# A change to a kernel

A Trainium2 kernel in Tile. Each change is traced through the code before it is run; then its result is given, and at the end why.

## The inputs

From the reference program:

~~~python
kernel_name = 'mk_xattn_seq_d1_seqx_r4_c4c494'
~~~

The reference program's inputs, by name, type and shape:

~~~text
x: float32 [32, 128, 512]
ctx_2048: float32 [32, 128, 512]
L0_xattn_ln1_w: float32 [512]
L0_xattn_ln1_b: float32 [512]
L0_xattn_ln2_w: float32 [512]
L0_xattn_ln2_b: float32 [512]
L0_xattn_maa_x: float32 [512]
L0_xattn_maa_w1: float32 [512, 160]
L0_xattn_maa_w2: float32 [5, 32, 512]
L0_xattn_maa_stack: float32 [5, 512]
L0_xattn_time_decay: float32 [512]
L0_xattn_decay_w1: float32 [512, 64]
L0_xattn_decay_w2: float32 [64, 512]
L0_xattn_faaaa: float32 [32, 16]
L0_xattn_Wr: float32 [512, 512]
L0_xattn_Wk: float32 [512, 512]
L0_xattn_Wv: float32 [512, 512]
L0_xattn_Wg: float32 [512, 512]
L0_xattn_Wo: float32 [512, 512]
L0_xattn_gn_w: float32 [512]
L0_xattn_gn_b: float32 [512]
L0_xattn_ffn_maa_k: float32 [512]
L0_xattn_ffn_maa_r: float32 [512]
L0_xattn_ffn_Wk: float32 [512, 512]
L0_xattn_ffn_Wr: float32 [512, 512]
L0_xattn_ffn_Wv: float32 [512, 512]
~~~

## The kernel

This version passes the check below.

~~~python
from contextlib import ExitStack
from itertools import chain
import concourse.bass as bass
import concourse.tile as tile
from concourse import mybir
from concourse.masks import make_identity
from concourse._compat import with_exitstack
F32 = mybir.dt.float32
I32 = mybir.dt.int32
AF = mybir.ActivationFunctionType
ALU = mybir.AluOpType
AX = mybir.AxisListType
P = 128
B, L, E = 32, 128, 512
H, S = 32, 16
NE = E // P
HE = P // S
GB = 4
NG = B // GB
N = GB * L
T2 = L // 2
DH = 8
NDH = S // DH
XM = 32
XD = 64
EPS = 1e-5
V_LN1W, V_LN1B, V_LN2W, V_LN2B, V_MAAX, V_MAA, V_TD, V_GNW, V_GNB, V_FK, V_FR = (
    0, 1, 2, 3, 4, 5, 10, 11, 12, 13, 14)
NV = 15
@with_exitstack
def rwkv6_block(ctx: ExitStack, tc: tile.TileContext, x, prev, s0, vecs, u, maa_w1, maa_w2,
                decay_w1, decay_w2, wr, wk, wv, wg, wo, fk, fr, fv, out):
    nc = tc.nc
    const = ctx.enter_context(tc.tile_pool(name="const", bufs=1))
    big = ctx.enter_context(tc.tile_pool(name="big", bufs=1))
    small = ctx.enter_context(tc.tile_pool(name="small", bufs=1))
    ps = ctx.enter_context(tc.tile_pool(name="ps", bufs=4, space=bass.MemoryType.PSUM))
    pacc = ctx.enter_context(tc.tile_pool(name="pacc", bufs=2, space=bass.MemoryType.PSUM))
    def load_x(g, which):
        xt = big.tile([P, GB, E], F32, tag="x", bufs=2, name=f"x{which}_{g}")
        nc.sync.dma_start(out=xt, in_=x[g * GB : (g + 1) * GB].rearrange("b t e -> t b e"))
        return xt
    def weight(ap, name):
        t = big.tile([P, NE, E], F32, tag="wt", bufs=2, name=name)
        nc.sync.dma_start(out=t, in_=ap.rearrange("(c p) o -> p c o", p=P))
        return t
    data = [dict() for _ in range(NG)]
    data[0]["x"] = load_x(0, 0)
    vec = const.tile([P, NV, NE], F32, name="vec")
    nc.sync.dma_start(out=vec, in_=vecs)
    pv = const.tile([P, 2, NE, B], F32, name="pv")
    nc.sync.dma_start(out=pv, in_=prev)
    u_sb = const.tile([P, S], F32, name="u_sb")
    for b in range(GB):
        nc.sync.dma_start(out=u_sb[b * H : (b + 1) * H, :], in_=u)
    w1_sb = const.tile([P, NE, 5 * XM], F32, name="w1_sb")
    nc.sync.dma_start(out=w1_sb, in_=maa_w1.rearrange("(c p) o -> p c o", p=P))
    w2a = const.tile([4 * XM, E], F32, name="w2a")
    nc.sync.dma_start(out=w2a, in_=maa_w2[0 : 4 * XM, :])
    w2b = const.tile([XM, E], F32, name="w2b")
    nc.sync.dma_start(out=w2b, in_=maa_w2[4 * XM : 5 * XM, :])
    dw1_sb = const.tile([P, NE, XD], F32, name="dw1_sb")
    nc.sync.dma_start(out=dw1_sb, in_=decay_w1.rearrange("(c p) o -> p c o", p=P))
    dw2_sb = const.tile([XD, E], F32, name="dw2_sb")
    nc.sync.dma_start(out=dw2_sb, in_=decay_w2)
    ident = const.tile([P, P], F32, name="ident")
    make_identity(nc, ident)
    mhalf = const.tile([P, GB], F32, name="mhalf")
    nc.gpsimd.memset(mhalf, -0.5)
    NWR = 2
    wrep = []
    for i in range(NWR):
        t = const.tile([P, DH, T2 + 1], F32, name=f"wrep{i}")
        nc.vector.memset(t[:, :, 0:1], 0.0)
        wrep.append(t)
    def rsqrt(x, name):
        y = small.tile([P, P], F32, tag="rsy", name=f"rsy_{name}")
        t = small.tile([P, P], F32, tag="rst", name=f"rst_{name}")
        nc.vector.tensor_scalar(t.bitcast(I32), x.bitcast(I32), 1, None, ALU.logical_shift_right)
        nc.vector.tensor_scalar(y.bitcast(I32), t.bitcast(I32), -1.0, float(0x5F3759DF), ALU.mult, ALU.add)
        for _ in range(3):
            nc.vector.tensor_tensor(t, y, y, ALU.mult)
            nc.vector.scalar_tensor_tensor(t, t, -0.5, x, ALU.mult, ALU.mult)
            nc.vector.scalar_tensor_tensor(y, t, 1.5, y, ALU.add, ALU.mult)
        return y
    def col(v, e):
        return vec[:, v, e : e + 1]
    def bt(ap):
        return ap.rearrange("p (b t) -> p b t", t=L)
    def layernorm_T(g, src, xh, vw, vb, which):
        stats = small.tile([P, GB, 6], F32, tag="stats", bufs=2, name=f"stats{which}_{g}")
        mv = small.tile([P, GB, 2], F32, tag="mv", bufs=2, name=f"mv{which}_{g}")
        for b in range(GB):
            nc.vector.bn_stats(stats[:, b, :], src[:, b, :])
            nc.vector.bn_aggr(mv[:, b, :], stats[:, b, :])
            if b % 2:
                yield
        rstd = small.tile([P, GB], F32, tag="rstd", bufs=2, name=f"rstd{which}_{g}")
        nc.vector.tensor_scalar(rstd, mv[:, :, 1], EPS, None, ALU.add)
        nc.gpsimd.tensor_tensor(rstd, rstd, mhalf, ALU.pow)
        nb = small.tile([P, GB], F32, tag="nb", bufs=2, name=f"nb{which}_{g}")
        nc.vector.scalar_tensor_tensor(nb, mv[:, :, 0], -1.0, rstd, ALU.mult, ALU.mult)
        for b in range(GB):
            nc.scalar.activation(xh[:, b, :], src[:, b, :], AF.Identity, bias=nb[:, b : b + 1],
                                 scale=rstd[:, b : b + 1])
        yield
        xnT = big.tile([P, NE * GB, L + 1], F32, tag="xnT", bufs=1, name=f"xnT{which}_{g}")
        nc.scalar.copy(xnT[:, :, 0].rearrange("p (e b) -> p e b", b=GB),
                       pv[:, 1 - which, :, g * GB : (g + 1) * GB])
        for e in range(NE):
            pt = ps.tile([P, N], F32, tag="ps", name=f"pt{which}_{g}_{e}")
            for b in range(GB):
                nc.tensor.transpose(pt[:, b * L : (b + 1) * L], xh[:, b, e * P : (e + 1) * P], ident)
            nc.scalar.activation(xnT[:, e * GB : (e + 1) * GB, 1 : L + 1], bt(pt), AF.Identity,
                                 bias=col(vb, e), scale=col(vw, e))
            yield
        sx = big.tile([P, NE, N], F32, tag="sx", bufs=1, name=f"sx{which}_{g}")
        nc.vector.tensor_tensor(
            sx.rearrange("p e (b t) -> p (e b) t", t=L), xnT[:, :, 0:L], xnT[:, :, 1 : L + 1], ALU.subtract)
        return xnT, sx
    def mixtile(name):
        return big.tile([P, NE, N], F32, tag="xmix", bufs=3, name=name)
    def mix(g, name, xnT, sx, v):
        o = mixtile(f"{name}_{g}")
        for e in range(NE):
            nc.vector.scalar_tensor_tensor(bt(o[:, e, :]), bt(sx[:, e, :]), col(v, e),
                                           xnT[:, e * GB : (e + 1) * GB, 1 : L + 1], ALU.mult, ALU.add)
        return o
    def project(g, name, w, xin):
        for e in range(NE):
            p = ps.tile([P, N], F32, tag="ps", name=f"{name}_{g}_{e}")
            for c in range(NE):
                nc.tensor.matmul(p, lhsT=w[:, c, e * P : (e + 1) * P], rhs=xin[:, c, :],
                                 start=(c == 0), stop=(c == NE - 1))
            yield e, p
    def to_lanes(dst, src):
        for e in range(NE):
            for b in range(GB):
                q = b * H + e * HE
                nc.sync.dma_start(out=dst[q : q + HE, :, :], in_=src[:, e, b * L : (b + 1) * L])
    def front(g, d):
        xt = d["x"]
        wkt = weight(wk, f"wk_{g}")
        xnT, sx = yield from layernorm_T(g, xt, xt, V_LN1W, V_LN1B, 0)
        yield
        xin = mix(g, "xin", xnT, sx, V_MAAX)
        pm = ps.tile([P, N], F32, tag="ps", name=f"pm_{g}")
        for c in range(NE):
            nc.tensor.matmul(pm, lhsT=w1_sb[:, c, 0 : 4 * XM], rhs=xin[:, c, :],
                             start=(c == 0), stop=(c == NE - 1))
        pm2 = ps.tile([P, N], F32, tag="ps", name=f"pm2_{g}")
        for c in range(NE):
            nc.tensor.matmul(pm2[0:XM, :], lhsT=w1_sb[:, c, 4 * XM : 5 * XM], rhs=xin[:, c, :],
                             start=(c == 0), stop=(c == NE - 1))
        yield
        tha = small.tile([4 * XM, N], F32, tag="tha", name=f"tha_{g}")
        nc.scalar.activation(tha, pm, AF.Tanh)
        thb = small.tile([XM, N], F32, tag="thb", name=f"thb_{g}")
        nc.scalar.activation(thb, pm2[0:XM, :], AF.Tanh)
        yield
        def mixed(m):
            x5 = mixtile(f"x5_{g}_{m}")
            lo, w2 = (tha[m * XM : (m + 1) * XM, :], w2a[m * XM : (m + 1) * XM, :]) if m < 4 else (thb, w2b)
            for e in range(NE):
                pp = ps.tile([P, N], F32, tag="ps", name=f"px_{g}_{m}_{e}")
                nc.tensor.matmul(pp, lhsT=w2[:, e * P : (e + 1) * P], rhs=lo, start=True, stop=True)
                nc.vector.scalar_tensor_tensor(x5[:, e, :], pp, col(V_MAA + m, e), sx[:, e, :], ALU.add, ALU.mult)
                yield
            x5v = x5.rearrange("p e (b t) -> p (e b) t", t=L)
            nc.vector.tensor_tensor(x5v, x5v, xnT[:, :, 1 : L + 1], ALU.add)
            return x5
        x5 = yield from mixed(1)
        yield
        pd = ps.tile([P, N], F32, tag="ps", name=f"pd_{g}")
        for c in range(NE):
            nc.tensor.matmul(pd[0:XD, :], lhsT=dw1_sb[:, c, :], rhs=x5[:, c, :], start=(c == 0), stop=(c == NE - 1))
        dlo = small.tile([XD, N], F32, tag="dlo", name=f"dlo_{g}")
        nc.scalar.activation(dlo, pd[0:XD, :], AF.Tanh)
        yield
        ev = mixtile(f"wT_{g}")
        for e in range(NE):
            p = ps.tile([P, N], F32, tag="ps", name=f"pw_{g}_{e}")
            nc.tensor.matmul(p, lhsT=dw2_sb[:, e * P : (e + 1) * P], rhs=dlo, start=True, stop=True)
            nc.scalar.activation(ev[:, e, :], p, AF.Exp, bias=col(V_TD, e))
            yield
        nc.scalar.activation(ev, ev, AF.Exp, scale=-1.0)
        d["w"] = big.tile([P, S, L], F32, tag="w", bufs=1, name=f"w_{g}")
        to_lanes(d["w"], ev)
        yield
        for m, name, w, nxt in ((0, "k", wkt, wv), (2, "v", None, wr), (3, "r", None, wg)):
            wt, wnext = (w or wnext), weight(nxt, f"wt{m}_{g}")
            x5 = yield from mixed(m)
            yield
            ev = mixtile(f"{name}T_{g}")
            for e, p in project(g, f"p{name}", wt, x5):
                yield
                nc.scalar.copy(ev[:, e, :], p)
                yield
            d[name] = big.tile([P, S, L], F32, tag=name, bufs=2, name=f"{name}_{g}")
            to_lanes(d[name], ev)
            yield
        x5 = yield from mixed(4)
        yield
        gate = d["gate"] = big.tile([P, NE, N], F32, tag="gate", bufs=2, name=f"gate_{g}")
        for e, p in project(g, "pg", wnext, x5):
            yield
            th = small.tile([P, N], F32, tag="th", name=f"thg_{g}_{e}")
            nc.scalar.activation(th, p, AF.Tanh, scale=0.5)
            nc.vector.scalar_tensor_tensor(gate[:, e, :], th, 1.0, p, ALU.add, ALU.mult)
            yield
    def wkv(g, d, side, total):
        r, k, v, w = d["r"], d["k"], d["v"], d["w"]
        pair = lambda ap: ap.rearrange("p c (n j) -> p c n j", j=2)
        r2, k2, v2, w2 = pair(r), pair(k), pair(v), pair(w)
        st = small.tile([P, S, S], F32, tag="st", bufs=2, name=f"st_{g}")
        nc.sync.dma_start(out=st, in_=s0[g * P : (g + 1) * P, :].rearrange("p (k d) -> p k d", d=S))
        qq = mixtile(f"rk_{g}").rearrange("p e (q t) -> p (e q) t", t=L)
        nc.vector.tensor_tensor(qq, r, k, ALU.mult)
        rk = small.tile([P, L], F32, tag="rk", name=f"rks_{g}")
        nc.vector.tensor_scalar(rk, qq[:, 0, :], u_sb[:, 0:1], None, ALU.mult)
        for q in range(1, S):
            nc.vector.scalar_tensor_tensor(rk, qq[:, q, :], u_sb[:, q : q + 1], rk, ALU.mult, ALU.add)
        pp = small.tile([P, S, T2], F32, tag="pp", name=f"pp_{g}")
        nc.vector.tensor_tensor(pp, r2[:, :, :, 1], k2[:, :, :, 0], ALU.mult)
        a10 = small.tile([P, T2], F32, tag="a10", name=f"a10_{g}")
        nc.vector.tensor_reduce(a10, pp.rearrange("p k n -> p n k"), AX.X, ALU.add)
        w01 = small.tile([P, S, T2], F32, tag="w01", name=f"w01_{g}")
        nc.vector.tensor_tensor(w01, w2[:, :, :, 0], w2[:, :, :, 1], ALU.mult)
        nc.vector.tensor_tensor(k2[:, :, :, 0], k2[:, :, :, 0], w2[:, :, :, 1], ALU.mult)
        nc.vector.tensor_tensor(r2[:, :, :, 1], r2[:, :, :, 1], w2[:, :, :, 0], ALU.mult)
        ysb = d["y"] = big.tile([P, GB * H, S], F32, tag="y", bufs=1, name=f"y_{g}")
        done, units = 0, NDH * (S + 1)
        for dh in range(NDH):
            ds = slice(dh * DH, (dh + 1) * DH)
            acc = pacc.tile([P, DH, P], F32, tag="acc", name=f"acc_{g}_{dh}")
            for q in range(S + 1):
                rm = big.tile([P, DH, L], F32, tag="rm", bufs=2, name=f"rm_{g}_{dh}_{q}")
                rm2 = pair(rm)
                if q < S:
                    wq = wrep[q % NWR]
                    nc.scalar.copy(wq[:, :, 1 : T2 + 1], w01[:, q : q + 1, :].to_broadcast([P, DH, T2]))
                    am = big.tile([P, DH, L], F32, tag="am", bufs=1, name=f"am_{g}_{dh}_{q}")
                    am2 = pair(am)
                    nc.gpsimd.tensor_tensor(am, v[:, ds, :], k[:, q : q + 1, :].to_broadcast([P, DH, L]), ALU.mult)
                    a = big.tile([P, DH, T2 + 1], F32, tag="a", bufs=2, name=f"a_{g}_{dh}_{q}")
                    nc.scalar.copy(a[:, :, 0], st[:, q, ds])
                    nc.gpsimd.tensor_tensor(a[:, :, 1 : T2 + 1], am2[:, :, :, 0], am2[:, :, :, 1], ALU.add)
                    af, wf = a.rearrange("p d n -> p (d n)"), wq.rearrange("p d n -> p (d n)")
                    nc.vector.tensor_tensor_scan(af, wf, af, 0.0, ALU.mult, ALU.add)
                    nc.vector.tensor_tensor(
                        rm2, a[:, :, 0:T2].unsqueeze(3).to_broadcast([P, DH, T2, 2]),
                        r2[:, q : q + 1, :, :].to_broadcast([P, DH, T2, 2]), ALU.mult)
                else:
                    nc.vector.tensor_tensor(rm, v[:, ds, :], rk.unsqueeze(1).to_broadcast([P, DH, L]), ALU.mult)
                    am = big.tile([P, DH, L], F32, tag="am", bufs=1, name=f"am_{g}_{dh}_{q}")
                    nc.vector.tensor_tensor(am[:, :, 0:T2], v2[:, ds, :, 0],
                                            a10.unsqueeze(1).to_broadcast([P, DH, T2]), ALU.mult)
                    nc.vector.tensor_tensor(rm2[:, :, :, 1], rm2[:, :, :, 1], am[:, :, 0:T2], ALU.add)
                for i in range(DH):
                    nc.tensor.matmul(acc[:, i, :], lhsT=rm[:, i, :], rhs=ident, is_transpose=True,
                                     start=(q == 0 and i % 4 == 0), stop=(q == S), skip_group_check=True)
                done += 1
                for _ in range(total * done // units - total * (done - 1) // units):
                    next(side, None)
            nc.scalar.copy(ysb.rearrange("p l d -> p d l")[:, ds, :], acc)
        for _ in side:
            pass
    def norm(g, d):
        y = d["y"]
        m1 = small.tile([P, P], F32, tag="m1", name=f"m1_{g}")
        nc.vector.tensor_reduce(m1, y, AX.X, ALU.add)
        nc.vector.tensor_scalar(m1, m1, 1.0 / S, None, ALU.mult)
        nc.vector.tensor_tensor(y, y, m1.unsqueeze(2).to_broadcast([P, P, S]), ALU.subtract)
        yield
        sq = mixtile(f"sq_{g}").rearrange("p e (l d) -> p (e l) d", d=S)
        nc.scalar.activation(sq, y, AF.Square)
        yield
        m2 = small.tile([P, P], F32, tag="m2", name=f"m2_{g}")
        nc.vector.tensor_reduce(m2, sq, AX.X, ALU.add)
        nc.vector.tensor_scalar(m2, m2, 1.0 / S, EPS, ALU.mult, ALU.add)
        rs = rsqrt(m2, f"gn_{g}")
        nc.vector.tensor_tensor(y, y, rs.unsqueeze(2).to_broadcast([P, P, S]), ALU.mult)
        yield
        yf = y.rearrange("p l d -> p (l d)")
        att = d["att"] = mixtile(f"att_{g}")
        for e in range(NE):
            pt = ps.tile([P, N], F32, tag="ps", name=f"pa_{g}_{e}")
            for b in range(GB):
                q = b * E + e * P
                nc.tensor.transpose(pt[:, b * L : (b + 1) * L], yf[:, q : q + P], ident)
            nc.scalar.activation(att[:, e, :], pt, AF.Identity, bias=col(V_GNB, e), scale=col(V_GNW, e))
            yield
    def back(g, d):
        wot = weight(wo, f"wo_{g}")
        x1 = load_x(g, 1)
        att, gate = d["att"], d["gate"]
        nc.vector.scalar_tensor_tensor(att, att, 0.5, gate, ALU.mult, ALU.mult)
        fkt = weight(fk, f"fk_{g}")
        yield
        for b in range(GB):
            p = ps.tile([P, E], F32, tag="ps", name=f"po_{g}_{b}")
            for c in range(NE):
                nc.tensor.matmul(p, lhsT=att[:, c, b * L : (b + 1) * L], rhs=wot[:, c, :],
                                 start=(c == 0), stop=(c == NE - 1))
            yield
            nc.vector.tensor_tensor(x1[:, b, :], p, x1[:, b, :], ALU.add)
            yield
        xh = mixtile(f"xh_{g}")
        xnT, sx = yield from layernorm_T(g, x1, xh, V_LN2W, V_LN2B, 1)
        yield
        xk = mix(g, "xk", xnT, sx, V_FK)
        frt = weight(fr, f"fr_{g}")
        yield
        kk = mixtile(f"kk_{g}")
        for e, p in project(g, "pk", fkt, xk):
            yield
            nc.scalar.activation(kk[:, e, :], p, AF.Relu)
            nc.scalar.activation(kk[:, e, :], kk[:, e, :], AF.Square)
            yield
        xr = mix(g, "xr", xnT, sx, V_FR)
        fvt = weight(fv, f"fv_{g}")
        yield
        for b in range(GB):
            p = ps.tile([P, E], F32, tag="ps", name=f"pr_{g}_{b}")
            for c in range(NE):
                nc.tensor.matmul(p, lhsT=xr[:, c, b * L : (b + 1) * L], rhs=frt[:, c, :],
                                 start=(c == 0), stop=(c == NE - 1))
            th = small.tile([P, E], F32, tag="th", name=f"thr_{g}_{b}")
            nc.scalar.activation(th, p, AF.Tanh, scale=0.5)
            yield
            p = ps.tile([P, E], F32, tag="ps", name=f"pv_{g}_{b}")
            for c in range(NE):
                nc.tensor.matmul(p, lhsT=kk[:, c, b * L : (b + 1) * L], rhs=fvt[:, c, :],
                                 start=(c == 0), stop=(c == NE - 1))
            yield
            nc.vector.scalar_tensor_tensor(th, th, 1.0, p, ALU.add, ALU.mult)
            nc.vector.scalar_tensor_tensor(x1[:, b, :], th, 0.5, x1[:, b, :], ALU.mult, ALU.add)
            nc.sync.dma_start(out=out[g * GB + b], in_=x1[:, b, :])
            yield
    n_front = 0
    for _ in front(0, data[0]):
        n_front += 1
    n_back = 45
    for g in range(NG):
        parts, total = [], 0
        if g > 0:
            parts += [norm(g - 1, data[g - 1]), back(g - 1, data[g - 1])]
            total += n_back
        if g + 1 < NG:
            def nxt(g=g):
                data[g + 1]["x"] = load_x(g + 1, 0)
                yield from front(g + 1, data[g + 1])
            parts.append(nxt())
            total += n_front
        wkv(g, data[g], chain(*parts), total)
    for _ in chain(norm(NG - 1, data[NG - 1]), back(NG - 1, data[NG - 1])):
        pass
def kernel(**inputs):
    import numpy as np
    import concourse.bacc as bacc
    from concourse.bass_utils import run_bass_kernel_spmd
    a = {n.removeprefix("L0_xattn_"): np.asarray(v) for n, v in inputs.items()}
    ctx = a["ctx_2048"]
    tiles = lambda v: v.reshape(v.shape[:-1] + (NE, P))
    vecs = np.stack([a["ln1_w"], a["ln1_b"], a["ln2_w"], a["ln2_b"], a["maa_x"], *a["maa_stack"],
                     a["time_decay"], a["gn_w"], a["gn_b"], a["ffn_maa_k"], a["ffn_maa_r"]])
    arrays = {
        "x": a["x"],
        "prev": tiles(ctx[:, 0:2, :]).transpose(3, 1, 2, 0),
        "s0": ctx[:, 2 : 2 + S, :].reshape(B * H, S * S),
        "vecs": tiles(vecs).transpose(2, 0, 1),
        "u": a["faaaa"],
        "maa_w1": a["maa_w1"],
        "maa_w2": a["maa_w2"].reshape(5 * XM, E),
        "decay_w1": a["decay_w1"],
        "decay_w2": a["decay_w2"],
    }
    for n, m in (("wr", "Wr"), ("wk", "Wk"), ("wv", "Wv"), ("wg", "Wg"), ("wo", "Wo"),
                 ("fk", "ffn_Wk"), ("fr", "ffn_Wr"), ("fv", "ffn_Wv")):
        arrays[n] = a[m].T
    arrays = {f"in_{n}": np.ascontiguousarray(v) for n, v in arrays.items()}
    nc = bacc.Bacc("TRN2", target_bir_lowering=False, num_devices=1)
    args = [nc.dram_tensor(n, v.shape, mybir.dt.from_np(v.dtype), kind="ExternalInput").ap()
            for n, v in arrays.items()]
    args.append(nc.dram_tensor("out_0", (B, L, E), F32, kind="ExternalOutput").ap())
    with tile.TileContext(nc) as tc:
        rwkv6_block(tc, *args)
    r = run_bass_kernel_spmd(nc, [arrays], core_ids=[0])
    return r.results[0]["out_0"]
~~~

## The check

Each version is built for the chip and then run in the instruction-level simulator with its race detector on. The run must end, and the outputs must be finite and agree with the reference within bounds. A version can fail by a data race, a semaphore race, a deadlock, NaN or inf, wrong values, a read of memory that it has not written, or a refusal by the build. The simulator fills memory that was never written with NaN and refuses most reads of bytes that still belong to an earlier tile. Tile gives a tile its slot at its first write; tiles of one tag take their slots in the order in which the code first writes them, while other ready work may be reordered; a deadlock over slots is found when the kernel is built.

## Change 1, to the kernel above

~~~diff
--- before.py
+++ after.py
@@ -208,26 +208,37 @@
             nc.scalar.activation(th, p, AF.Tanh, scale=0.5)
             nc.vector.scalar_tensor_tensor(gate[:, e, :], th, 1.0, p, ALU.add, ALU.mult)
             yield
-    def wkv(g, d, side, total):
-        r, k, v, w = d["r"], d["k"], d["v"], d["w"]
-        pair = lambda ap: ap.rearrange("p c (n j) -> p c n j", j=2)
-        r2, k2, v2, w2 = pair(r), pair(k), pair(v), pair(w)
+    def pair(ap):
+        return ap.rearrange("p c (n j) -> p c n j", j=2)
+    def prep(g, d):
+        r, k, w = d["r"], d["k"], d["w"]
+        r2, k2, w2 = pair(r), pair(k), pair(w)
         st = small.tile([P, S, S], F32, tag="st", bufs=2, name=f"st_{g}")
         nc.sync.dma_start(out=st, in_=s0[g * P : (g + 1) * P, :].rearrange("p (k d) -> p k d", d=S))
         qq = mixtile(f"rk_{g}").rearrange("p e (q t) -> p (e q) t", t=L)
         nc.vector.tensor_tensor(qq, r, k, ALU.mult)
-        rk = small.tile([P, L], F32, tag="rk", name=f"rks_{g}")
+        yield
+        rk = small.tile([P, L], F32, tag="rk", bufs=2, name=f"rks_{g}")
         nc.vector.tensor_scalar(rk, qq[:, 0, :], u_sb[:, 0:1], None, ALU.mult)
         for q in range(1, S):
             nc.vector.scalar_tensor_tensor(rk, qq[:, q, :], u_sb[:, q : q + 1], rk, ALU.mult, ALU.add)
+            if q % 5 == 0:
+                yield
         pp = small.tile([P, S, T2], F32, tag="pp", name=f"pp_{g}")
         nc.vector.tensor_tensor(pp, r2[:, :, :, 1], k2[:, :, :, 0], ALU.mult)
-        a10 = small.tile([P, T2], F32, tag="a10", name=f"a10_{g}")
+        a10 = small.tile([P, T2], F32, tag="a10", bufs=2, name=f"a10_{g}")
         nc.vector.tensor_reduce(a10, pp.rearrange("p k n -> p n k"), AX.X, ALU.add)
-        w01 = small.tile([P, S, T2], F32, tag="w01", name=f"w01_{g}")
+        yield
+        w01 = small.tile([P, S, T2], F32, tag="w01", bufs=2, name=f"w01_{g}")
         nc.vector.tensor_tensor(w01, w2[:, :, :, 0], w2[:, :, :, 1], ALU.mult)
         nc.vector.tensor_tensor(k2[:, :, :, 0], k2[:, :, :, 0], w2[:, :, :, 1], ALU.mult)
         nc.vector.tensor_tensor(r2[:, :, :, 1], r2[:, :, :, 1], w2[:, :, :, 0], ALU.mult)
+        d.update(st=st, rk=rk, a10=a10, w01=w01)
+        yield
+    def wkv(g, d, sides):
+        r, k, v = d["r"], d["k"], d["v"]
+        r2, v2 = pair(r), pair(v)
+        st, rk, a10, w01 = d["st"], d["rk"], d["a10"], d["w01"]
         ysb = d["y"] = big.tile([P, GB * H, S], F32, tag="y", bufs=1, name=f"y_{g}")
         done, units = 0, NDH * (S + 1)
         for dh in range(NDH):
@@ -260,11 +271,14 @@
                     nc.tensor.matmul(acc[:, i, :], lhsT=rm[:, i, :], rhs=ident, is_transpose=True,
                                      start=(q == 0 and i % 4 == 0), stop=(q == S), skip_group_check=True)
                 done += 1
-                for _ in range(total * done // units - total * (done - 1) // units):
-                    next(side, None)
+                for side, total, share in sides:
+                    upto = lambda n: min(total, int(total * n / (share * units)))
+                    for _ in range(upto(done) - upto(done - 1)):
+                        next(side, None)
             nc.scalar.copy(ysb.rearrange("p l d -> p d l")[:, ds, :], acc)
-        for _ in side:
-            pass
+        for side, _, _ in sides:
+            for _ in side:
+                pass
     def norm(g, d):
         y = d["y"]
         m1 = small.tile([P, P], F32, tag="m1", name=f"m1_{g}")
@@ -337,23 +351,24 @@
             nc.vector.scalar_tensor_tensor(x1[:, b, :], th, 0.5, x1[:, b, :], ALU.mult, ALU.add)
             nc.sync.dma_start(out=out[g * GB + b], in_=x1[:, b, :])
             yield
-    n_front = 0
-    for _ in front(0, data[0]):
-        n_front += 1
-    n_back = 45
+    def first(g):
+        if g > 0:
+            data[g]["x"] = load_x(g, 0)
+        yield from front(g, data[g])
+        yield from prep(g, data[g])
+    def last(g):
+        yield from norm(g, data[g])
+        yield from back(g, data[g])
+    n_first = sum(1 for _ in first(0))
+    n_last = 45
     for g in range(NG):
-        parts, total = [], 0
+        sides = []
         if g > 0:
-            parts += [norm(g - 1, data[g - 1]), back(g - 1, data[g - 1])]
-            total += n_back
+            sides.append((last(g - 1), n_last, 1.0))
         if g + 1 < NG:
-            def nxt(g=g):
-                data[g + 1]["x"] = load_x(g + 1, 0)
-                yield from front(g + 1, data[g + 1])
-            parts.append(nxt())
-            total += n_front
-        wkv(g, data[g], chain(*parts), total)
-    for _ in chain(norm(NG - 1, data[NG - 1]), back(NG - 1, data[NG - 1])):
+            sides.append((first(g + 1), n_first, 0.85))
+        wkv(g, data[g], sides)
+    for _ in last(NG - 1):
         pass
 def kernel(**inputs):
     import numpy as np
~~~

### Trace

1. The diff, hunk by hunk.
- `wkv` is split. `prep(g, d)` makes `st`, `qq` (tag `xmix`), `rk`, `pp`, `a10` and `w01`, scales `k` and `r` in place, and yields between parts. Tags `rk`, `a10` and `w01` go from one buffer to two. `pair` becomes a shared function.
- `wkv` takes `sides`, a list of (generator, total, share), and advances each of them in every unit.
- The driver gains `first` (load, front, prep) and `last` (norm, back). The two were chained and now run side by side, touching tags `xnT`, `sx`, `xmix`, `wt`, `x`, `th` and `ps`.

2. Names and data in `prep`. `d.update(st=st, rk=rk, a10=a10, w01=w01)` is the last work of `prep`. `first(0)` is exhausted by `sum(1 for _ in first(0))`, and `first(g + 1)` by the drain loop at the end of `wkv(g)`. The reads `d["st"], d["rk"], d["a10"], d["w01"]` in the next `wkv` therefore find written tiles. `wkv` still takes `d["v"]`, and `w` is no longer needed there. The order inside `prep` is as before: `qq` and `pp` are made before `k2` and `r2` are scaled, and `w01` reads unscaled `w2`. Values are preserved.

3. The lambda: `upto = lambda n: min(total, ...)` captures loop variables, but it is called inside the same iteration, so late binding does no harm. The float product can be off by one step, and the drain absorbs that.

4. Space, since three tags double. Bytes per partition follow.
- `const`: vec 240, pv 1024, u 64, w1 2560, w2a 2048, w2b 2048, dw1 1024, dw2 2048, ident 512, mhalf 16, two wrep 2*2080 = 4160. Sum 15744.
- `big`: x 16384, wt 16384, xnT 16*129*4 = 8256, sx 8192, xmix 3*8192 = 24576, w 8192, k, v and r 3*16384 = 49152, gate 16384, y 8192, rm 8192, am 4096, a 2*2080 = 4160. Sum 172160.
- `small` after the change: rsy 512, rst 512, stats 192, mv 64, rstd 32, nb 32, tha 2048, thb 2048, dlo 2048, th 2048, st 2048, rk 1024, pp 4096, a10 512, w01 8192, m1 512, m2 512. Sum 26432.
The total is 15744 + 172160 + 26432 = 214336.

5. Is there room for 214336? The Trainium skill's SBUF page gives 224 KiB active per partition less a 16 KiB descriptor scratch, about 208 KiB = 212992 bytes. Before the change the total was 214336 - (512 + 256 + 4096) = 209472, which fits with 3520 bytes to spare. The change adds 4864 bytes and passes the limit by 1344. Padding of small tiles could only increase it. Partition count does not help, because a tile of fewer partitions still takes its bytes on all 128. The figure on the page is written as approximate, so a small doubt remains, but the passing total lies under it and the new one over it.

6. PSUM: `ps` takes 4 banks, and `pacc` takes two tiles of 8*128*4 = 4096 bytes, which is 4 banks. All 8 are used and unchanged.

7. Side by side, can slots cycle? Count resumes. `front`: layernorm 7, then 1, pm 1, tanh 1, mixed(1) 4+1, dlo 1, ev 4, lanes 1, which is 21. Three projections of 4+1+8+1 = 14 bring 63. mixed(4) 4+1 makes 68 and gate 8 makes 76. `prep` adds 1+3+1+1 = 6, so `n_first` = 82. Units are 2*17 = 34.

8. In `wkv(0)` only `first(1)` runs, in its own order: no interleaving of two holders. In `wkv(1)`, `first(2)` advances int(82*n/28.9) and `last(0)` int(45*n/34).
- `xnT0_2` is first written on resume 4 of `first(2)`, at unit 2.
- Its last reader is the add in `mixed(4)`, resume 68, at unit 24.
- In `last(0)`, norm takes 7 resumes, back 1+8 to 16, layernorm to 19; `xnT1_0` is written on resume 20, at unit 16 (45*16/34 = 21.2; at 15 it is 19.8).
- `xk_0`, tag `xmix`, is written on resume 25, at unit 19 (25.1).

9. `xnT` has `bufs=1`, so `xnT1_0` waits for `x5_2_4`'s add to release `xnT0_2`. `x5_2_4` is an `xmix` tile whose first write comes at unit 23, after `xk_0` in code order, so it waits its turn behind `xk_0`. `xk_0` reads `xnT1_0` in `mix`. The ring is closed: `xnT1_0`, `xnT0_2`, `x5_2_4`, `xk_0`, `xnT1_0`. Reordering of other ready work cannot open it, since both tag orders are fixed. Four `pt1_0_e` tiles would moreover fill `ps` while waiting for `xnT1_0`.

10. Remaining: `y_1` is written after dh 0, unit 17, and `y_0` is last read by norm's resume 7 at unit 6, so that closes. `w` with one buffer is last read in `prep(1)`, drained before `front(2)` begins.

11. Weighing. Two faults stand: a space total 1344 bytes over the SBUF budget, and a slot ring through `xnT` and `xmix` in `wkv(1)`. Both would be met at build time. The pools need their room before tiles of the second group can be placed, so the space refusal is expected first; the deadlock would be the failure if the usable limit were larger than the page's figure. The forecast is a build refusal for lack of space, with deadlock as the close second.

Verdict before the run: the build refuses it (chance of passing: 3 in 100).

### Result

The version was refused by the build.

~~~text
ValueError: Not enough space for pool "small" with 25.875 kb per partition, max_allocated=0 in MemoryType.SB. There was 24.3125 kb per partition left
  Pool allocated at kernel.py:36
  line 402, in kernel: rwkv6_block(tc, *args)
~~~

## Trying a fix

Steps 4 and 5 found this: pool "small" needs 25.875 kb and 24.3125 kb is left, 1.5625 kb short. A dead `qq` can hold the 4 kb of `pp`, so the doubled tags stay. Step 9's ring needs the streams in turn, with `prep` kept in the second.

~~~diff
--- before.py
+++ after.py
@@ -225,5 +225,5 @@
             if q % 5 == 0:
                 yield
-        pp = small.tile([P, S, T2], F32, tag="pp", name=f"pp_{g}")
+        pp = qq[:, 0 : S // 2, :].rearrange("p q (i n) -> p (q i) n", n=T2)
         nc.vector.tensor_tensor(pp, r2[:, :, :, 1], k2[:, :, :, 0], ALU.mult)
         a10 = small.tile([P, T2], F32, tag="a10", bufs=2, name=f"a10_{g}")
@@ -363,10 +363,12 @@
     n_last = 45
     for g in range(NG):
-        sides = []
+        parts, total = [], 0
         if g > 0:
-            sides.append((last(g - 1), n_last, 1.0))
+            parts.append(last(g - 1))
+            total += n_last
         if g + 1 < NG:
-            sides.append((first(g + 1), n_first, 0.85))
-        wkv(g, data[g], sides)
+            parts.append(first(g + 1))
+            total += n_first
+        wkv(g, data[g], [(chain(*parts), total, 0.85)])
     for _ in last(NG - 1):
         pass
~~~

"small" falls to 21.875 kb, under 24.3125. `pp` is written only after every `rk` step has read `qq`. In turn, `xnT1` is dead before the next `xnT0`, three `xmix` slots suffice, and `norm` frees `y` before unit 17. The doubled `st`, `rk`, `a10` and `w01` cover `prep` beside `wkv`. The new risks are the regrouped view of `qq` and a tight slot order; both look small. Chance of passing: 90 in 100.

The patched version passed the check.

The run confirms that the build accepts the pools and the outputs agree; it was not run on a chip. The patch cures the space fault: `pp` lies in the dead `qq`, and `rk`, `a10` and `w01` stay doubled. `chain(*parts)` gives up the overlap of `last(g - 1)` with `first(g + 1)`, while `prep` still runs beside `wkv`. No run tested the patch without the `chain(*parts)` hunk, so the ring of step 9 is unproven.

## Why change 1 failed

The rule that decides is the message's: a pool that does not fit in what is left of SBUF is refused. The change adds 512 + 256 + 4096 = 4864 bytes per partition. The passing kernel held `rk`, `a10` and `w01` in one buffer each, so its `small` took 21632 bytes and fitted with 3264 to spare.

On a chip. The build refuses this version, so no program exists and nothing reaches a chip.

The trace in hindsight. Steps 4 and 5 decided it, by the right cause. Step 4: "rstd 32, nb 32" should be 64 each after padding to 32 bytes, so "Sum 26432" is 26496; "vec 240" and "mhalf 16" pad to 256 and 32, so "Sum 15744" is 15776 and "214336" is 214432. Step 5: "209472" is 209568 with padding, "passes the limit by 1344" is 1600 bytes by the message, and "3520 bytes to spare" is 3264. Step 11 repeats "1344 bytes over". The message settles step 5's doubt about the approximate limit: `const` and `big` take 187936 bytes and 24896 are left, so the limit is 212832, which is 160 bytes under the 212992 of step 5. The resume counts of steps 7 and 8 recount correctly. No run tested the slot ring of step 9. The patched version does not have it: `chain(*parts)` finishes `last(g - 1)` before `first(g + 1)` begins.

To carry over. When a change adds tiles or buffers to SBUF pools, or makes tiles larger, sum every pool per partition with each buffer padded to 32 bytes, and compare the growth with the spare bytes.
